# A change to a kernel

A Trainium2 kernel in raw Bass. Each change is traced through the code before it is run; then its result is given, and at the end why.

## The inputs

From the reference program:

~~~python
kernel_name = 'mk_seq_preln_d2_jaxref_r8_4b84d8'
~~~

The reference program's inputs, by name, type and shape:

~~~text
L0_attn_in_features: float32 [16, 256, 128]
L0_attn_Wq: float32 [128, 128]
L0_attn_Wk: float32 [128, 128]
L0_attn_Wv: float32 [128, 128]
L0_attn_Wo: float32 [128, 128]
L0_ffn_router_w: float32 [128, 8]
L0_ffn_router_b: float32 [8]
L0_ffn_w1: float32 [8, 128, 512]
L0_ffn_b1: float32 [8, 512]
L0_ffn_w2: float32 [8, 512, 128]
L0_ffn_b2: float32 [8, 128]
L1_attn_wq: float32 [64, 128]
L1_attn_wk: float32 [64, 128]
L1_attn_wv: float32 [64, 128]
L1_attn_wo: float32 [128, 64]
L1_ffn_w_gate: float32 [128, 8]
L1_ffn_b_gate: float32 [8]
L1_ffn_W1: float32 [8, 128, 512]
L1_ffn_b1: float32 [8, 512]
L1_ffn_W2: float32 [8, 512, 128]
L1_ffn_b2: float32 [8, 128]
~~~

## The kernel

This version passes the check below. Parts that the changes do not touch are left out, as marked.

~~~python
import concourse.bass as bass
from concourse import mybir
from concourse.alu_op_type import AluOpType as ALU
from contextlib import ExitStack
F32 = mybir.dt.float32
BF16 = mybir.dt.bfloat16
I32 = mybir.dt.int32
ACT = mybir.ActivationFunctionType
AX = mybir.AxisListType
P = 128
NSEQ, S, D = 16, 256, 128
TPS = S // P
NT = NSEQ * TPS
H, DH = 16, 8
# ... lines 15 to 17 left out
E = 8
ROUTED = ((0, 6), (6, 8), (14, 8))
LATE = 22
HANDED = 4
YRING = 8
KS = NPART * NPART * DH
KM = KS + NPART
MASKED = -1e30
def counts(value):
    return not isinstance(value, int) or value > 0
def value(eng, v):
    return v if isinstance(v, int) else eng.to_reg(v)
def load_pack(nc, sp, t, dram, w):
    sp.dma_start(t["wpack0"][:, :, 0:PK], dram[f"wpack{w}"]).then_inc(t["packs_loaded"], 16)
    sp.dma_start(t["wpack0"][:, :, PK:PK + D], dram[f"b2r{w}"].unsqueeze(0).to_broadcast([P, E, D])).then_inc(t["packs_loaded"], 16)
def head_of(u, j):
    return 8 * (u // 2) + 2 * j + u % 2
def scatter_rows(nc, t, scattered, k, i):
    nc.gpsimd.indirect_dma_start(out=t["queue0"], out_offset=bass.IndirectOffsetOnAxis(ap=t["rseats"][:, k, i:i + 1], axis=0),
                                 in_=t["rxr"][:, i, k, :], in_offset=None).then_inc(scattered, 16)
def causal_attention(nc, t, dram, scratch):
    NU = 12
    NB = 4
    LEAD = 3
    EARLY = LEAD * TPS
    WR, LD = 1, NPART + NPART * NPART
    x, mean, rstd = t["x"], t["mean"], t["rstd"]
    with ExitStack() as ctx:
        def sb(name, shape, dt):
            return ctx.enter_context(nc.sbuf_tensor(name, shape, dt))
        def sem(name):
            return ctx.enter_context(nc.semaphore(name))
# ... lines 50 to 56 stand in the diff
        mres = sb("mres", [P, TPS, H], F32)
        mpad = sb("mpad", [P, TPS, P], BF16)
        mparts = mpad[:, :, 0:NPART * H].rearrange("p s (a h) -> p s a h", h=H)
        mT = sb("mT", [NPART * H, S], BF16)
        pT = [sb(f"pT{u}", [P, 3 * 512], F32) for u in range(NQ)]
        oT = [sb(f"oT{i}", [P, NQ // 2, S], F32) for i in range(2)]
        rcp = sb("rcp", [P, TPS, H], F32)
        on = sb("on", [P, TPS, D], F32)
        turn = sb("turn", [P, NQ], F32)
        onT = sb("onT", [D, S], F32)
        rxr, rseats, top, filled, cst = t["rxr"], t["rseats"], t["top"], t["filled"], t["cst"]
        rxrT = [sb(f"rxrT{i}", [D, 512], F32) for i in range(2)]
        rlg, rcand, rl2, rcmax = sb("rlg", [P, 8, E], F32), sb("rcand", [P, 8, E], F32), sb("rl2", [P, 8, E], F32), sb("rcmax", [P, 8], F32)
        rpick, rplace, rposf = sb("rpick", [P, 17, E], BF16), sb("rplace", [P, 16, E], F32), sb("rposf", [P, 16], F32)
        qst, kst, vaug = t["qst"], t["kst"], t["vaug"]
        ident, identb = t["ident"], t["identb"]
        max_ps = ctx.enter_context(nc.psum_tensor("max_ps", [P, 2, 512], F32))
        sc_ps = ctx.enter_context(nc.psum_tensor("sc_ps", [P, 3, 512], F32))
        av_ps = ctx.enter_context(nc.psum_tensor("av_ps", [P, 512], F32))
        mix_ps = ctx.enter_context(nc.psum_tensor("mix_ps", [P, 2, 512], F32))
        xn_ready, xnT_done, xnT_ready = sem("xn_ready"), sem("xnT_done"), sem("xnT_ready")
        qk_done, part1_ready, resid_ready = sem("qk_done"), sem("part1_ready"), sem("resid_ready")
        part2_ready, parts_ready = sem("part2_ready"), sem("parts_ready")
        parts_stored = [sem(f"parts_stored{i}") for i in range(2)]
        stack_loaded = [sem(f"stack_loaded{i}") for i in range(NB)]
        def transfers(c, r, n, k):
            return (c + (n - r)) * (k * 16 // n)
        unit_done, unit_reduced = sem("unit_done"), sem("unit_reduced")
        msplit, mparts_ready = sem("msplit"), sem("mparts_ready")
        mT_done, mT_ready, mrows_loaded = sem("mT_done"), sem("mT_ready"), sem("mrows_loaded")
        v_done, v_ready = sem("v_done"), sem("v_ready")
        scores_done, probs_ready, probs_causal, av_done, oT_ready = sem("scores_done"), sem("probs_ready"), sem("probs_causal"), sem("av_done"), sem("oT_ready")
        o_done, rcp_ready, on_ready = sem("o_done"), sem("rcp_ready"), sem("on_ready")
        onT_done, onT_ready, out_done, x_added = sem("onT_done"), sem("onT_ready"), sem("out_done"), sem("x_added")
        stats_done = sem("stats_done")
# ... lines 92 to 98 stand in the diff
        r_lg_done, r_lg_read, r_picked, r_ranked = sem("r_lg_done"), sem("r_lg_read"), sem("r_picked"), sem("r_ranked")
        r_rank_read, r_seated, scattered = sem("r_rank_read"), sem("r_seated"), t["scattered"]
        def stage(b):
            return (b // 4 - 1, "ABCD"[b % 4]) if b >= 4 else (-1, "")
        def half(g, h):
            first, n = ROUTED[g]
            return (first, 4) if h == 0 else (first + 4, n - 4)
        def bank_of(c):
            return 1 - c % 2 if isinstance(c, int) and c < LEAD else 1
        def v_bank(c):
            return 0 if isinstance(c, int) and c == 0 else 1
        def unit_heads(k):
            return (0, 4 * k, 4) if k < 4 else (1, 2 * (k - 4), 2)
        block = ctx.enter_context(nc.Block(no_gpsimd_drain=True))
        def stack_free(eng, c, r, shifted):
            stored, read = transfers(c, r % 2, 2, WR), NQ * (c - 3)
            eng.wait_ge(parts_stored[r % 2], stored)
            if counts(shifted):
                eng.wait_ge(mrows_loaded, shifted * 16)
            if counts(read):
                eng.wait_ge(scores_done, read)
        def load_keys(eng, c, r):
            for i in range(NPART):
                rows = slice(NPART * i * DH, NPART * (i + 1) * DH)
                eng.dma_start(kst[r][rows, :, :], scratch[r % 2][1].rearrange("a d h s -> (a d) (h s)")).then_inc(stack_loaded[r], 16)
        def load_queries(eng, c, r):
            for i in range(NPART):
                for a in range(NPART):
                    rows = slice((NPART * i + a) * DH, (NPART * i + a + 1) * DH)
                    eng.dma_start(qst[r][rows, :, :], scratch[r % 2][0, i].rearrange("d h s -> d (h s)")).then_inc(stack_loaded[r], 16)
        def run(eng, body, prologue, tail):
            prologue()
            for b in range(NSEQ):
                body(b, b % NB, s1=b + LEAD < NSEQ, s2=b + 1 < NSEQ, s4=b > 0)
            tail(NSEQ - 1, (NSEQ - 1) % NB)
        @block.tensor
        def _(pe):
            def transpose_x(c, r, normed):
                pe.wait_ge(xn_ready, c + 1)
                if counts(normed):
                    pe.wait_ge(on_ready, normed * 2)
                if isinstance(c, int) and c == 0:
                    pe.wait_ge(ident_ready, 2)
                before = c - 1 if isinstance(c, int) and c < LEAD else c
                if counts(before):
                    pe.wait_ge(resid_ready, before)
                for s in range(TPS):
                    last = nc.tensor.transpose(mix_ps[:, bank_of(c), s * P:(s + 1) * P], xn[:, s, :], ident[:])
                last.then_inc(xnT_done, 1)
            def turn_rows(b, g, h, pair):
                first, n = half(g, h)
                i = first + 2 * pair
                if 2 * pair >= n:
                    return
                bank = 1 - pair
                pe.wait_ge(r_xr_ready, i + 2)
                pe.wait_ge(on_ready, 2 * b)
                if bank == 1:
                    pe.wait_ge(resid_ready, min(b + LEAD, NSEQ))
                for k in range(2):
                    last = nc.tensor.transpose(mix_ps[:, bank, S + k * P:S + (k + 1) * P], rxr[:, i + k, 0, 0:D], ident[:])
                last.then_inc(r_xrT_done, 1)
            def turned(b):
                g, at = stage(b)
                return sum(half(g, at == "C")) // 2 if at in ("B", "C") else 0
            def logits(b, g, h):
                first, n = half(g, h)
                pe.wait_ge(r_xrT_ready, turned(b))
                pe.wait_ge(consts_loaded, 16 * 10)
                for k in range(n):
                    last = nc.tensor.matmul(mix_ps[:, 0, k * E:(k + 1) * E], rxrT[h][:, k * P:(k + 1) * P], t["wr0"][:],
                                            start=True, stop=True)
                last.then_inc(r_lg_done, 1)
            def rank(g):
                J = 2 * ROUTED[g][1]
                pe.wait_ge(r_picked, g + 1)
                out = mix_ps[:, 0, 0:(J + 1) * E].rearrange("p (j e) -> p j e", e=E)
                nc.tensor.matmul(out.rearrange("p j e -> p (j e)"), t["before"][:], rpick[:, 0:J + 1, :].rearrange("p j e -> p (j e)"),
                                 start=True, stop=False, skip_group_check=True)
                for j in range(J):
                    last = nc.tensor.matmul(out[:, j + 1:J + 1, :], t["onesb"][:],
                                            rpick[:, j:j + 1, :].to_broadcast([P, J - j, E]), start=False, stop=(j == J - 1),
                                            skip_group_check=True)
                last.then_inc(r_ranked, 1)
            def project_qk(c, r):
                g, at = stage(c - LEAD)
                if at in ("B", "C"):
                    pe.wait_ge(r_xrT_ready, half(g, at == "C")[0] // 2 + 1)
                pe.wait_ge(xnT_ready, c + 1)
                if isinstance(c, int) and c == 0:
                    pe.wait_ge(wqk_loaded, 32)
                nc.tensor.matmul(mix_ps[:, bank_of(c), 0:S], t["wq0"][:], xnT[r][:], start=True, stop=True)
                nc.tensor.matmul(mix_ps[:, bank_of(c), S:2 * S], t["wk0"][:], xnT[r][:], start=True, stop=True).then_inc(qk_done, 1)
            def project_v(c, r, normed, projected):
                if turned(c - 1):
                    pe.wait_ge(r_xrT_ready, turned(c - 1))
                pe.wait_ge(xnT_ready, c + 1)
# ... lines 196 to 246 left out
            def values(c, r, u):
                if u == 0:
                    pe.wait_ge(v_ready, 2 * (c + 1))
                pe.wait_ge(probs_causal, c * NQ + u + 1)
                if u == 0 and counts(c):
                    pe.wait_ge(oT_ready, c)
                col = (u // 2) * S
                for j in range(4):
                    nc.tensor.matmul(av_ps[32 * j:32 * j + 32, col:col + S], vaug[r % 2][:, 0, head_of(u, j), :], pT[u][:, j * S:(j + 1) * S],
                                     start=(u % 2 == 0), stop=False, tile_position=(0, 32 * j), skip_group_check=True)
                for j in range(4):
                    last = nc.tensor.matmul(av_ps[32 * j:32 * j + 32, col + P:col + S], vaug[r % 2][:, 1, head_of(u, j), :],
                                            pT[u][:, 4 * S + j * P:4 * S + (j + 1) * P], start=False, stop=(u % 2 == 1),
                                            tile_position=(0, 32 * j), skip_group_check=True)
                last.then_inc(av_done, 1)
# ... lines 262 to 270 left out
            def t_v(c):
                return c + 2 if not isinstance(c, int) else min(c + 2, NSEQ)
            def transpose_on(c):
                pe.wait_ge(on_ready, 2 * (c + 1))
                for s in range(TPS):
                    last = nc.tensor.transpose(mix_ps[:, 0, s * P:(s + 1) * P], on[:, s, :], ident[:])
                last.then_inc(onT_done, 1)
            def project_out(c):
                if turned(c + 1):
                    pe.wait_ge(r_xrT_ready, turned(c + 1))
                pe.wait_ge(onT_ready, c + 1)
                for s in range(TPS):
                    last = nc.tensor.matmul(mix_ps[:, 0, S + s * P:S + (s + 1) * P], onT[:, s * P:(s + 1) * P],
                                            t["wo0"][:], start=True, stop=True)
                last.then_inc(out_done, 1)
            def prologue():
                transpose_x(0, 0, 0)
                transpose_x(1, 1, 0)
                project_qk(0, 0)
                project_qk(1, 1)
                transpose_x(2, 2, 0)
                project_qk(2, 2)
                project_v(0, 0, 0, 2)
                pe.wait_ge(ident_ready, 3)
                for k in range(NU):
                    unit(0, 0, k)
                transpose_max(0)
            def body(b, r, s1=True, s2=True, s4=True):
                before, after, later = (r - 1) % NB, (r + 1) % NB, (r + LEAD) % NB
                projected = b + LEAD + 1 if s1 else NSEQ
                g, at = stage(b)
                def next_units(*ks):
                    if s2:
# ... lines 304 to 329 stand in the diff
                if s1:
# ... lines 331 to 338 stand in the diff
                if s4:
                    project_out(b - 1)
                if at == "B":
                    logits(b, g, 0)
                if at == "C":
                    logits(b, g, 1)
# ... lines 345 to 355 stand in the diff
            run(pe, body, prologue, tail)
        @block.scalar
        def _(act):
            def copy_xT(c, r):
                act.wait_ge(xnT_done, c + 1)
                if counts(c - NB + 1):
                    act.wait_ge(v_done, c - NB + 1)
# ... lines 363 to 368 stand in the diff
                    act.wait_ge(parts_stored[r % 2], transfers(c - 2, r % 2, 2, WR))
                nc.scalar.copy(parts[r % 2][:, :, 0, :], mix_ps[:, bank_of(c), :].rearrange("p (w s) -> p w s", w=2)).then_inc(part1_ready, 1)
            def copy_mT(c, r):
                act.wait_ge(mT_done, c + 1)
                if counts(c * 16):
                    act.wait_ge(mrows_loaded, c * 16)
                nc.scalar.copy(mT[:], max_ps[:, 0, :].bitcast(BF16)[0:NPART * H, 0:S]).then_inc(mT_ready, 1)
            def exp(c, u):
                act.wait_ge(scores_done, c * NQ + u + 1)
                if counts((c - 1) * NQ + u + 1):
                    act.wait_ge(av_done, (c - 1) * NQ + u + 1)
                nc.scalar.activation(pT[u][:], sc_ps[:].rearrange("p a s -> p (a s)"), ACT.Exp,
                                     scale=float(DH) ** -0.5).then_inc(probs_ready, 1)
            def take_oT(c, r):
                act.wait_ge(av_done, NQ * (c + 1))
                nc.scalar.copy(oT[r % 2][:].rearrange("p u s -> p (u s)"), av_ps[:]).then_inc(oT_ready, 1)
            def copy_onT(c):
                act.wait_ge(onT_done, c + 1)
                if counts(c):
                    act.wait_ge(out_done, c)
                nc.scalar.copy(onT[:], mix_ps[:, 0, 0:S]).then_inc(onT_ready, 1)
            def route_deviations(g):
                first, n = ROUTED[g]
                act.wait_ge(r_var_ready, g + 1)
                nc.scalar.activation(ntmp[:, 4, first:first + n], ntmp[:, 3, first:first + n], ACT.Sqrt, bias=t["eps"][:]).then_inc(r_std_ready, 1)
                nc.scalar.activation(idle[:], t["eps"][:], ACT.Exp)
            def take_rows(g, h, pair):
                first, n = half(g, h)
                i = first + 2 * pair
                if 2 * pair >= n:
                    return
                act.wait_ge(r_xrT_done, i // 2 + 1)
# ... lines 401 to 408 left out
                act.wait_ge(v_done, c + 1)
                if counts(NQ * (c - 1)):
                    act.wait_ge(av_done, NQ * (c - 1))
                pairs = vaug[r % 2][:].rearrange("p s (g i) w -> p (s g) i w", i=2)
                for i in range(2):
                    nc.scalar.copy(pairs[:, :, i, (DH + 1) * i:(DH + 1) * i + DH],
                                   mix_ps[:, v_bank(c), 0:S].rearrange("p (g i d) -> p g i d", i=2, d=DH)[:, :, i, :]).then_inc(v_ready, 1)
            def standard_deviations(n, tiles):
                act.wait_ge(var_ready, n)
                nc.scalar.activation(ntmp[:, 4, tiles], ntmp[:, 3, tiles], ACT.Sqrt, bias=t["eps"][:]).then_inc(std_ready, 1)
            def prologue():
                act.wait_ge(eps_ready, 1)
                nc.scalar.activation(idle[:], t["eps"][:], ACT.Sqrt)
                act.wait_ge(ones_ready, 1)
                for c in range(NB):
                    act.dma_start(kst[c][KS:KM, :, :].rearrange("a h s -> a (h s)").rearrange("a (n k) -> a n k", k=P),
                                  ones_row[:].unsqueeze(1).to_broadcast([NPART, H * S // P, P])).then_inc(ones_loaded, 16)
                standard_deviations(1, slice(0, EARLY))
                copy_xT(0, 0)
                copy_xT(1, 1)
                first_part(0, 0)
                first_part(1, 1)
                copy_xT(2, 2)
                stack_free(act, 0, 0, 0)
                load_queries(act, 0, 0)
                act.wait_ge(vaug_ready, 6)
                take_v(0, 0)
                first_part(2, 2)
                standard_deviations(2, slice(EARLY, NT))
                copy_mT(0, 0)
            def body(b, r, s1=True, s2=True, s4=True):
# ... lines 440 to 445 stand in the diff
                    second_rows(g, 0)
                if at == "C":
                    second_rows(g, 1)
                exp(b, 0)
                if s1:
                    copy_xT(b + LEAD, (r + LEAD) % NB)
                if at == "B":
                    take_rows(g, 0, 0)
                if at == "C":
                    take_rows(g, 1, 0)
                if s4:
                    copy_onT(b - 1)
                exp(b, 1)
                if at == "B":
                    take_rows(g, 0, 1)
                if at == "C":
                    take_rows(g, 1, 1)
                if s1:
                    first_part(b + LEAD, (r + LEAD) % NB)
                exp(b, 2)
                exp(b, 3)
                if s2:
                    take_v(b + 1, (r + 1) % NB)
                    copy_mT(b + 1, (r + 1) % NB)
            def tail(b, r):
                take_oT(b, r)
                copy_onT(b)
            run(act, body, prologue, tail)
        @block.vector
        def _(dve):
            def token_stats(first, end, closes):
                for i in range(first, end):
                    last = nc.vector.bn_stats(stats[:, i, :], x[:, i, :])
                if closes:
                    last.then_inc(scaling, 1)
            def scales(n, first, end):
                ts = slice(first, end)
                me, m2e, mo, m2o = stats[:, ts, 1], stats[:, ts, 2], stats[:, ts, 4], stats[:, ts, 5]
                dve.wait_ge(scaling, 4 * n - 3)
                nc.vector.tensor_tensor(mean[:, ts], me, mo, ALU.add)
                nc.vector.tensor_tensor(ntmp[:, 0, ts], me, mo, ALU.subtract)
                nc.vector.tensor_tensor(ntmp[:, 1, ts], m2e, m2o, ALU.add).then_inc(scaling, 1)
                dve.wait_ge(scaling, 4 * n - 2)
                nc.vector.tensor_scalar(mean[:, ts], mean[:, ts], 0.5, None, ALU.mult)
                nc.vector.scalar_tensor_tensor(out=ntmp[:, 2, ts], in0=ntmp[:, 0, ts], scalar=0.25, in1=ntmp[:, 0, ts],
                                               op0=ALU.mult, op1=ALU.mult).then_inc(scaling, 1)
                dve.wait_ge(scaling, 4 * n - 1)
                nc.vector.scalar_tensor_tensor(out=ntmp[:, 3, ts], in0=ntmp[:, 1, ts], scalar=1.0 / D, in1=ntmp[:, 2, ts],
                                               op0=ALU.mult, op1=ALU.add).then_inc(var_ready, 1)
                dve.wait_ge(std_ready, n)
                nc.vector.reciprocal(rstd[:, ts], ntmp[:, 4, ts]).then_inc(scaling, 1)
                dve.wait_ge(scaling, 4 * n)
            def normalise(c):
                if counts(c):
                    dve.wait_ge(xnT_done, c)
                for s in range(TPS):
                    i = c * TPS + s
                    last = nc.vector.tensor_scalar(xn[:, s, :], x[:, bass.ds(i, 1), :].rearrange("p a d -> p (a d)"),
                                                   mean[:, bass.ds(i, 1)], rstd[:, bass.ds(i, 1)], ALU.subtract, ALU.mult)
                last.then_inc(xn_ready, 1)
# ... lines 506 to 561 left out
            def route_scales(g):
# ... lines 563 to 566 left out
                dve.wait_ge(xn_ready, (first + n) // TPS)
                nc.vector.tensor_tensor(mean[:, ts], me, mo, ALU.add)
                nc.vector.tensor_tensor(ntmp[:, 0, ts], me, mo, ALU.subtract)
                link(nc.vector.tensor_tensor(ntmp[:, 1, ts], m2e, m2o, ALU.add))
                nc.vector.tensor_scalar(mean[:, ts], mean[:, ts], 0.5, None, ALU.mult)
# ... lines 572 to 575 left out
            def route_inverse(g):
                first, n = ROUTED[g]
                dve.wait_ge(r_std_ready, g + 1)
                link(nc.vector.reciprocal(rstd[:, first:first + n], ntmp[:, 4, first:first + n]))
            def route_rows(g, lo, hi):
                first, n = ROUTED[g]
                for i in range(first + lo, first + min(hi, n)):
                    nc.vector.tensor_scalar(rxr[:, i, 0, 0:D], x[:, i, :], mean[:, i:i + 1], rstd[:, i:i + 1],
# ... lines 584 to 627 left out
                link(nc.vector.tensor_tensor(rplace[:, 0:J, :], rplace[:, 0:J, :], rpick[:, 0:J, :], ALU.mult))
                link(nc.vector.reduce_sum(rposf[:, 0:J], rplace[:, 0:J, :], axis=AX.X))
                nc.vector.tensor_copy(rseats[:, :, first:first + n], rposf[:, 0:J].rearrange("p (k t) -> p k t", k=2)).then_inc(r_seated, 1)
                dve.wait_ge(r_seated, g + 1)
            def take_constants():
                dve.wait_ge(consts_loaded, 16 * 10)
                nc.vector.tensor_copy(t["before"][:], t["tri"][:, 0:P])
                nc.vector.tensor_copy(t["onesb"][:], t["tri"][:, P:2 * P])
                nc.vector.tensor_copy(rxr[:, :, :, D:D + 1].bitcast(I32).rearrange("p t k a -> p t (k a)"), t["ids"][:])
                nc.vector.memset(rpick[:], 0.0)
                o = E + NTHR + n_tiles(2)
                link(nc.vector.tensor_copy(filled[:], cst[:, o:o + E]))
            def prologue():
                nc.vector.memset(t["eps"][:], EPS).then_inc(eps_ready, 1)
                nc.vector.memset(mpad[:], 0.0)
                for va in vaug:
                    nc.vector.memset(va[:], 0.0).then_inc(vaug_ready, 1)
                dve.wait_ge(vaug_ready, 2)
                for va in vaug:
                    for i in range(2):
                        nc.vector.memset(va[:].rearrange("p s (g i) w -> p (s g) i w", i=2)[:, :, i, (DH + 1) * i + DH:(DH + 1) * i + DH + 1], 1.0).then_inc(vaug_ready, 1)
                dve.wait_ge(x_early, 16)
                token_stats(0, EARLY, 1)
                scales(1, 0, EARLY)
                normalise(0)
                normalise(1)
                residual(0, 0)
                normalise(2)
                residual(1, 1)
                dve.wait_ge(x_rest, 16)
                token_stats(EARLY, (EARLY + NT) // 2, 0)
# ... lines 659 to 664 stand in the diff
                for k in range(NU):
                    reduce_unit(0, k)
                split_max(0)
            def body(b, r, s1=True, s2=True, s4=True):
                def next_units(*ks):
                    if s2:
                        for k in ks:
                            reduce_unit(b + 1, k)
                g, at = stage(b)
                if b == 1:
# ... lines 675 to 682 stand in the diff
                next_units(2, 3, 4, 5)
                if at == "A" and g:
                    seat(g - 1)
                if at == "D":
                    first_top(g)
                next_units(6)
                if at == "A":
                    route_inverse(g)
                    route_rows(g, 0, 1)
                if at == "B":
                    route_rows(g, 4, 6)
                if at == "D":
                    first_pick(g)
                next_units(7)
                if s1:
                    residual(b + LEAD, (r + LEAD) % NB)
                if at == "A":
                    route_rows(g, 1, 2)
                if at == "D":
                    second_top(g)
                next_units(8)
                if at == "A":
                    route_rows(g, 2, 4)
                if at == "B":
                    route_rows(g, 6, 8)
                if at == "D":
                    second_pick(g)
                next_units(9, 10, 11)
                if s2:
                    split_max(b + 1)
                if at == "B":
                    take_logits(g, 0)
                if at == "C":
                    take_logits(g, 1)
                if b == NSEQ - 1:
# ... lines 718 to 722 left out
                if s4:
# ... lines 724 to 730 left out
        def _(pool):
# ... lines 732 to 753 left out
            def prologue():
# ... lines 755 to 764 left out
                for c in range(LEAD):
                    other_parts(c, c)
            def body(b, r, s1=True, s2=True, s4=True):
# ... lines 768 to 775 left out
                if s1:
                    other_parts(b + LEAD, (r + LEAD) % NB)
                drop_future(b, 3)
                if at in ("A", "B", "C") and g:
# ... lines 780 to 786 left out
        def _(sp):
# ... lines 788 to 803 left out
            def prologue():
                xv = dram["x"].rearrange("(t p) d -> p t d", p=P)
                sp.dma_start(x[:, 0:EARLY, :], xv[:, 0:EARLY, :]).then_inc(x_early, 16)
                for name in ("wq0", "wk0"):
                    sp.dma_start(t[name][:], dram[name]).then_inc(wqk_loaded, 16)
                sp.dma_start(x[:, EARLY:NT, :], xv[:, EARLY:NT, :]).then_inc(x_rest, 16)
# ... lines 810 to 824 left out
            def body(b, r, s1=True, s2=True, s4=True):
                if s1:
                    store_parts(b + LEAD, (r + LEAD) % NB)
                if s2:
                    load_rows(b + 1, (r + 1) % NB)
                if b == NSEQ - 2:
                    sp.wait_ge(scores_done, NQ * b)
                    load_pack(nc, sp, t, dram, 0)
                if s1:
                    load_stack(b + LEAD, (r + LEAD) % NB, b + 2)
# ... lines 835 to 837 left out
CAP = NT * P
# ... lines 839 to 843 left out
def n_tiles(slots):
    return 2 * (((slots * NT * P - E) // RT + E + 1) // 2)
# ... lines 846 to 949 left out
def experts(nc, t, dram, ys):
    GT = NT - LATE
# ... lines 952 to 955 left out
    SLOTS = NSEQ + 4
    ts = slice(LATE, NT)
    pads, tidx, ident, wpack = t["pads"], t["tidx"], t["ident"], t["wpack0"]
    queue = (t["queue0"], t["queue1"])
    x, mean, rstd, stats, ntmp, top, filled, cst = (t[n] for n in ("x", "mean", "rstd", "stats", "ntmp", "top", "filled", "cst"))
# ... lines 961 to 964 left out
    with ExitStack() as ctx:
        def sb(name, shape, dt=F32):
            return ctx.enter_context(nc.sbuf_tensor(f"{name}_e", shape, dt))
        def ring(name, shape, n=2, dt=F32):
            return [sb(f"{name}{i}", shape, dt) for i in range(n)]
        def ps(name, shape):
            return ctx.enter_context(nc.psum_tensor(f"{name}_e", shape, F32))
        def sem(name):
            return ctx.enter_context(nc.semaphore(f"{name}_e"))
# ... lines 974 to 976 left out
        back = sb("back", [P, 2, LATE, D])
        flat = back[:].rearrange("p k t d -> p (k t d)")
        xrT = [flat[:, h * 4 * P:(h + 1) * 4 * P] for h in range(3)]
        lg1, cand1, l2 = (sb(n, [P, GT, E]) for n in ("lg1", "cand1", "l2"))
        cmax1, pick1 = sb("cmax1", [P, GT]), sb("pick1", [P, J + 1, E], BF16)
        place1, posf1, gtmp = sb("place1", [P, J, E]), sb("posf1", [P, J]), sb("gtmp", [P, 3, NT])
        AT, B, BT, centre, wrc = sb("AT", [D, D]), sb("B", [D, WL]), sb("BT", [D, D]), sb("centre", [D, D]), sb("wrc", [D, E])
        xn, xnT = ring("xn", [P, TPS, D]), ring("xnT", [D, S])
        g_sb, t1, m_sb = ring("g", [D, D]), ring("t1", [D, D]), ring("m", [D, WL + E])
        shift, turn = sb("shift", [P, NT]), sb("turn", [P, 2 * len(LATER) + 1])
        terms, lg, gexp, gsum = sb("terms", [P, NT, 2 * E]), sb("lg", [P, NT, E]), sb("gexp", [P, 8, E]), sb("gsum", [P, 8])
        cand, cmax = sb("cand", [P, 8, E]), sb("cmax", [P, 8])
        pick, place, posf = sb("pick", [P, 9, E], BF16), sb("place", [P, 8, E]), sb("posf", [P, 8])
# ... lines 990 to 996 left out
        xt_loaded = [sem(f"xt_loaded{i}") for i in range(XRING)]
        y_stored = t["y_stored"]
        xT_done, xT_ready, w_ready, go_ready, biased = sem("xT_done"), sem("xT_ready"), sem("w_ready"), sem("go_ready"), sem("biased")
        h_done, hT_ready, y_done, y_ready, step = sem("h_done"), sem("hT_ready"), sem("y_done"), sem("y_ready"), sem("step")
        var1_ready, std1_ready = sem("var1_ready"), sem("std1_ready")
        xr1_ready, both_ready, xrT_done, xrT_ready = sem("xr1_ready"), sem("both_ready"), sem("xrT_done"), sem("xrT_ready")
        lg1_done, picked1, ranked1, seated1, gate1_exp = sem("lg1_done"), sem("picked1"), sem("ranked1"), sem("seated1"), sem("gate1_exp")
        weighed, added, combined = sem("weighed"), sem("added"), sem("combined")
        var_ready, std_ready, shift_ready = sem("var_ready"), sem("std_ready"), sem("shift_ready")
        centre_ready, ab_done, ab_ready = sem("centre_ready"), sem("ab_done"), sem("ab_ready")
        xn_ready, g_done, xg_ready, t1_done, t1_ready = sem("xn_ready"), sem("g_done"), sem("xg_ready"), sem("t1_done"), sem("t1_ready")
        m_done, m_ready, o_done, x_added = sem("m_done"), sem("m_ready"), sem("o_done"), sem("x_added")
        xr_ready, picked, ranked, seated = sem("xr_ready"), sem("picked"), sem("ranked"), sem("seated")
        gate_in, gate_exp, gated = sem("gate_in"), sem("gate_exp"), sem("gated")
# ... lines 1011 to 1041 left out
        def _(pool):
            last_place = [pool.to_reg(2 * NT * P - 1), pool.to_reg(NT * P - 1)]
# ... lines 1044 to 1097 left out
        def _(sp):
# ... lines 1099 to 1133 left out
            def load_back(c):
                first, n = PIECES[c]
                if c == FIRST_PIECES:
                    sp.wait_ge(combined, NT - LATE)
# ... lines 1138 to 1161 left out
        def _(dve):
# ... lines 1163 to 1194 left out
            def late_scales():
                me, m2e, mo, m2o = (stats[:, ts, k] for k in (1, 2, 4, 5))
                nc.vector.tensor_tensor(mean[:, ts], me, mo, ALU.add)
                nc.vector.tensor_tensor(ntmp[:, 0, ts], me, mo, ALU.subtract)
                link(nc.vector.tensor_tensor(ntmp[:, 1, ts], m2e, m2o, ALU.add))
                nc.vector.tensor_scalar(mean[:, ts], mean[:, ts], 0.5, None, ALU.mult)
# ... lines 1201 to 1204 left out
            def late_rows():
                dve.wait_ge(std1_ready, 1)
                link(nc.vector.reciprocal(rstd[:, ts], ntmp[:, 4, ts]))
                for i in range(LATE, NT):
                    nc.vector.tensor_scalar(rxr[:, i, 0, 0:D], x[:, i, :], mean[:, i:i + 1], rstd[:, i:i + 1],
# ... lines 1210 to 1248 left out
            def scales(first, n):
                tt = slice(first, first + n)
                me, m2e, mo, m2o = stats[:, tt, 1], stats[:, tt, 2], stats[:, tt, 4], stats[:, tt, 5]
                nc.vector.tensor_tensor(mean[:, tt], me, mo, ALU.add)
                nc.vector.tensor_tensor(ntmp[:, 0, tt], me, mo, ALU.subtract)
                link(nc.vector.tensor_tensor(ntmp[:, 1, tt], m2e, m2o, ALU.add))
                nc.vector.tensor_scalar(mean[:, tt], mean[:, tt], 0.5, None, ALU.mult)
                link(nc.vector.scalar_tensor_tensor(out=ntmp[:, 2, tt], in0=ntmp[:, 0, tt], scalar=0.25, in1=ntmp[:, 0, tt],
                                                    op0=ALU.mult, op1=ALU.mult))
                nc.vector.scalar_tensor_tensor(out=ntmp[:, 3, tt], in0=ntmp[:, 1, tt], scalar=1.0 / D, in1=ntmp[:, 2, tt],
                                               op0=ALU.mult, op1=ALU.add).then_inc(var_ready, 1)
            def inverse(n, first, k):
                dve.wait_ge(std_ready, n + 1)
                link(nc.vector.reciprocal(rstd[:, first:first + k], ntmp[:, 4, first:first + k]))
            def normalise(i):
                if i >= 2:
                    dve.wait_ge(g_done, i - 1)
                for s in range(TPS):
                    j = i * TPS + s
                    last = nc.vector.tensor_scalar(xn[i % 2][:, s, :], x[:, j, :], mean[:, j:j + 1], rstd[:, j:j + 1], ALU.subtract, ALU.mult)
                last.then_inc(xn_ready, 1)
# ... lines 1270 to 1281 left out
            def choose(g):
# ... lines 1283 to 1285 left out
                nc.vector.scalar_tensor_tensor(out=shift[:, tt], in0=mean[:, tt], scalar=-1.0, in1=rstd[:, tt],
                                               op0=ALU.mult, op1=ALU.mult).then_inc(shift_ready, 1)
                link(nc.vector.tensor_tensor(src, src, over_e(rstd[:, tt]), ALU.mult))
# ... lines 1289 to 1317 left out
            def slot(i):
# ... lines 1319 to 1321 left out
                if i + 1 < NSEQ:
                    normalise(i + 1)
# ... lines 1324 to 1332 left out
                if 0 <= i - 1 < NSEQ:
                    last = add_x(i - 1)
                    if i in routed:
                        link(last)
                        dve.wait_ge(xn_ready, i)
# ... lines 1338 to 1343 left out
            def first_work(i):
# ... lines 1345 to 1375 left out
                if i == SLOT - 1:
                    combine_rows(2)
                    inverse(0, 0, TPS * SCALED[0][1])
                    normalise(0)
# ... lines 1380 to 1427 left out
        def _(act):
# ... lines 1429 to 1433 left out
            def relu(i):
# ... lines 1435 to 1437 left out
                for s in range(2):
                    act.wait_ge(h_done, i * 2 + s + 1)
                    for c in range(FC):
                        last = nc.scalar.activation(hT[i % 2][:, s, c, :], h_ps[h_bank(i)][:, s, c * RT:(c + 1) * RT],
                                                    ACT.Relu, bias=wb[i % 4][:, s, FF + c:FF + c + 1])
# ... lines 1443 to 1452 left out
            def take_products():
                act.wait_ge(ab_done, 1)
                nc.scalar.copy(AT[:], l_ps[:, 0:D])
                nc.scalar.mul(B[:, 0:D], l_ps[:, D:2 * D], (3.0 / DL) ** 0.5)
# ... lines 1457 to 1460 left out
            def take_router():
                act.wait_ge(ab_done, 2)
                nc.scalar.copy(B[:, D:WL], l_ps[:, 3 * D + E:3 * D + 2 * E]).then_inc(ab_ready, 1)
# ... lines 1464 to 1467 left out
            def deviations(n, first, k):
                act.wait_ge(var_ready, n + 1)
                nc.scalar.activation(ntmp[:, 4, first:first + k], ntmp[:, 3, first:first + k], ACT.Sqrt, bias=t["eps"][:]).then_inc(std_ready, 1)
# ... lines 1471 to 1486 left out
            def route_rows(h):
                g, first, n = halves[h]
                act.wait_ge(shift_ready, g + 1)
                for j in range(first, first + n):
                    nc.scalar.activation(rxr[:, j, 0, 0:D], rxr[:, j, 1, 0:D], ACT.Identity, bias=shift[:, j:j + 1], scale=rstd[:, j:j + 1]).then_inc(xr_ready, 1)
# ... lines 1492 to 1496 left out
            def slot(i):
                if i < NSEQ:
                    take_xg(i)
                if 0 <= i - 1 < NSEQ:
# ... lines 1501 to 1507 left out
                if i < NSEQ:
# ... lines 1509 to 1521 left out
            nc.scalar.activation(ntmp[:, 4, ts], ntmp[:, 3, ts], ACT.Sqrt, bias=t["eps"][:]).then_inc(std1_ready, 1)
# ... lines 1523 to 1561 left out
        def _(pe):
# ... lines 1563 to 1592 left out
            def turn_rows(h):
                first, n = CUTS[h]
                pe.wait_ge(xr1_ready, first + n)
                if h:
                    pe.wait_ge(xrT_ready, h)
                for k in range(n):
                    last = nc.tensor.transpose(l_ps[:, k * P:(k + 1) * P], rxr[:, LATE + first + k, 0, 0:D], ident[:])
                last.then_inc(xrT_done, 1)
# ... lines 1601 to 1607 left out
            def rank_late():
                pe.wait_ge(picked1, 1)
                nc.tensor.matmul(ranks1.rearrange("p j e -> p (j e)"), t["before"][:], pick1[:].rearrange("p j e -> p (j e)"),
# ... lines 1611 to 1626 left out
            def turn(i):
                pe.wait_ge(xn_ready, i + 1)
# ... lines 1629 to 1632 left out
                for s in range(TPS):
                    nc.tensor.transpose(x_ps[:, s * P:(s + 1) * P], xn[i % 2][:, s, :], ident[:])
                for s in range(TPS):
                    last = nc.tensor.matmul(g_ps, xn[i % 2][:, s, :], xn[i % 2][:, s, :], start=(s == 0), stop=(s == TPS - 1))
# ... lines 1637 to 1640 left out
            def second_product(i):
# ... lines 1642 to 1646 left out
                nc.tensor.matmul(m_ps, t1[i % 2][:], B[:], start=True, stop=True).then_inc(m_done, 1)
# ... lines 1648 to 1654 left out
            def rank(g):
# ... lines 1656 to 1662 left out
                nc.tensor.matmul(out.rearrange("p j e -> p (j e)"), t["before"][:], pick[:, 0:n + 1, :].rearrange("p j e -> p (j e)"),
# ... lines 1664 to 1668 left out
            def slot_begin(i):
                if i < NSEQ:
                    turn(i)
                if 0 <= i - 1 < NSEQ:
                    second_product(i - 1)
            def slot_end(i):
                if i < NSEQ:
                    first_product(i)
                if 0 <= i - 1 < NSEQ:
# ... lines 1678 to 1681 left out
            for i in range(NI1 + 1):
# ... lines 1683 to 1696 left out
                if i == 0:
                    turn_rows(0)
                    turn_rows(1)
                if i == 1:
                    turn_rows(2)
# ... lines 1702 to 1723 left out
def program(nc, dram):
    ys = nc.dram_tensor("expert_rows", (2 * NT * P, D), F32).ap()
    scratch = [nc.dram_tensor(f"parts_scratch{i}", (2, NPART, DH, H, S), BF16).ap() for i in range(2)]
    with ExitStack() as ctx:
# ... lines 1728 to 1736 left out
        alloc(ctx, ("x", [P, NT, D], F32), ("stats", [P, NT, 6], F32), ("mean", [P, NT], F32), ("rstd", [P, NT], F32),
              ("ntmp", [P, 5, NT], F32), ("eps", [P, 1], F32), ("ident", [P, P], F32), ("identb", [P, P], BF16),
              ("wr0", [D, E], F32), ("br0", [P, E], F32), ("wr1", [D, E], F32), ("br1", [P, E], F32),
              ("cst", [P, NCST], F32), ("ids", [P, NT, 2], I32), ("tri", [P, 2 * P], F32), ("before", [P, P], BF16), ("onesb", [P, P], BF16),
              ("wq1", [DL, D], F32), ("wkv1", [DL, 2 * D], F32), ("wo1", [DL, D], F32),
              ("gates", [P, 2, NT], F32), ("pads", [P, 2 * NIT], I32), ("tidx", [P, 2, 2 * NIT], I32), ("tails", [P, E], I32), ("nothing", [P, 2 * (D + 1)], F32),
              ("rxr", [P, NT, 2, D + 1], F32), ("rseats", [P, 2, NT], mybir.dt.uint32), ("top", [P, 2, NT], F32), ("filled", [P, E], F32), ("wpack0", [P, E, PK + D], F32))
# ... lines 1744 to 1755 left out
def kernel(**inputs):
# ... lines 1757 to 1774 left out
    arrays = {
        "x": lay(x.reshape(NT * P, D)),
# ... lines 1777 to 1786 left out
        "ids": lay(_np.arange(2)[None, None, :] * (NT * P) + _np.arange(NT)[None, :, None] * P + _np.arange(P)[:, None, None]).astype(_np.int32),
# ... lines 1788 to 1790 left out
    dram["out"] = nc.dram_tensor("out_x", (NT * P, D), F32, kind="ExternalOutput").ap()
# ... lines 1792 to 1794 left out
~~~

## The check

Each version is built for the chip and then run in the instruction-level simulator with its race detector on. The run must end, and the outputs must be finite and agree with the reference within bounds. A version can fail by a data race, a semaphore race, a deadlock, NaN or inf, wrong values, a read of memory that it has not written, or a refusal by the build. The simulator fills memory that was never written with NaN and refuses most reads of bytes that still belong to an earlier tile.

## Change 1, to the kernel above

~~~diff
--- before.py
+++ after.py
@@ -50,7 +50,7 @@
         xn = sb("xn", [P, TPS, D], F32)
         xnT = [sb(f"xnT{i}", [D, S], F32) for i in range(NB)]
         parts = [sb(f"parts{i}", [P, 2, NPART, S], BF16) for i in range(2)]
-        idle = sb("idle", [P, 1], F32)
+        idle, offset = sb("idle", [P, 1], F32), sb("offset", [P, NT], F32)
         resid = sb("resid", [P, 2, S], F32)
         ones_row = sb("ones_row", [NPART, P], BF16)
         mx = sb("mx", [P, TPS, H], F32)
@@ -92,7 +92,7 @@
         x_early, x_rest, wqk_loaded, wvo_loaded, consts_loaded = sem("x_early"), sem("x_rest"), sem("wqk_loaded"), sem("wvo_loaded"), sem("consts_loaded")
         blank, ident_ready, ones_ready, vaug_ready, eps_ready = sem("blank"), sem("ident_ready"), sem("ones_ready"), sem("vaug_ready"), sem("eps_ready")
         ones_loaded = sem("ones_loaded")
-        scaling, var_ready, std_ready = sem("scaling"), sem("var_ready"), sem("std_ready")
+        scaling, var_ready, std_ready, offset_ready = sem("scaling"), sem("var_ready"), sem("std_ready"), sem("offset_ready")
         stats, ntmp = t["stats"], t["ntmp"]
         r_step, r_var_ready, r_std_ready, r_xr_ready = sem("r_step"), sem("r_var_ready"), sem("r_std_ready"), sem("r_xr_ready")
         r_xrT_done, r_xrT_ready, r_both_ready = sem("r_xrT_done"), sem("r_xrT_ready"), sem("r_both_ready")
@@ -304,26 +304,23 @@
                         for k in ks:
                             unit(b + 1, after, k)
                 if s4:
-                    values(b - 1, before, 3)
                     transpose_max(b)
                 next_units(0, 1)
                 if s4:
                     transpose_o(b - 1, before)
                 next_units(2, 3)
+                if s1:
+                    transpose_x(b + LEAD, later, b)
+                if s4:
+                    transpose_on(b - 1)
                 scores(b, r, 0)
                 next_units(4)
                 if at == "B":
                     turn_rows(b, g, 0, 0)
+                    turn_rows(b, g, 0, 1)
                 if at == "C":
                     turn_rows(b, g, 1, 0)
-                if s1:
-                    transpose_x(b + LEAD, later, b)
-                if at == "B":
-                    turn_rows(b, g, 0, 1)
-                if at == "C":
                     turn_rows(b, g, 1, 1)
-                if s4:
-                    transpose_on(b - 1)
                 next_units(5)
                 scores(b, r, 1)
                 next_units(6)
@@ -331,8 +328,8 @@
                     project_qk(b + LEAD, later)
                 next_units(7)
                 scores(b, r, 2)
+                next_units(8)
                 values(b, r, 0)
-                next_units(8)
                 values(b, r, 1)
                 scores(b, r, 3)
                 next_units(9, 10)
@@ -345,11 +342,11 @@
                 if at == "D":
                     rank(g)
                 next_units(11)
-                values(b, r, 2)
                 if s2:
                     project_v(b + 1, after, b, projected)
+                values(b, r, 2)
+                values(b, r, 3)
             def tail(b, r):
-                values(b, r, 3)
                 transpose_o(b, r)
                 transpose_on(b)
                 project_out(b)
@@ -363,6 +360,13 @@
                 if counts(c - NB + 1):
                     act.wait_ge(qk_done, c - NB + 1)
                 nc.scalar.copy(xnT[r][:], mix_ps[:, bank_of(c), 0:S]).then_inc(xnT_ready, 1)
+            def normalise(c):
+                act.wait_ge(offset_ready, 1)
+                act.wait_ge(xnT_done, c)
+                for s in range(TPS):
+                    i = c * TPS + s
+                    last = nc.scalar.activation(xn[:, s, :], x[:, i, :], ACT.Identity, bias=offset[:, i:i + 1], scale=rstd[:, i:i + 1])
+                last.then_inc(xn_ready, 1)
             def first_part(c, r):
                 act.wait_ge(qk_done, c + 1)
                 if counts(c - 1):
@@ -440,6 +444,8 @@
                 g, at = stage(b)
                 if s4:
                     take_oT(b - 1, (r - 1) % NB)
+                if s1:
+                    normalise(b + LEAD)
                 if at == "A":
                     route_deviations(g)
                 if at == "B":
@@ -659,6 +665,8 @@
                 residual(2, 2)
                 token_stats((EARLY + NT) // 2, NT, 1)
                 scales(2, EARLY, NT)
+                nc.vector.scalar_tensor_tensor(out=offset[:, EARLY:NT], in0=mean[:, EARLY:NT], scalar=-1.0, in1=rstd[:, EARLY:NT],
+                                               op0=ALU.mult, op1=ALU.mult).then_inc(offset_ready, 1)
                 nc.vector.memset(t["nothing"][:], 0.0)
                 nc.vector.memset(t["pads"][:], 0.0)
                 nc.vector.memset(t["tables"][-1][:], 0.0)
@@ -675,8 +683,6 @@
                     take_constants()
                 if at == "A":
                     route_scales(g)
-                if s1:
-                    normalise(b + LEAD)
                 next_units(0, 1)
                 if s4:
                     normalise_o(b - 1)
~~~

### Trace

**1. Hunks in order.**
- Allocation: adds `offset` [P, NT] F32 (128 bytes per partition) and the semaphore `offset_ready`.
- PE body, first part: `values(b-1,3)` leaves the head. `transpose_x(b+3)` (mix bank 1, columns 0:256) and `transpose_on(b-1)` (bank 0, columns 0:256) move ahead of `scores(b,0)`. Both `turn_rows` now come after them (pair 0 in bank 1, pair 1 in bank 0, columns 256:512).
- PE body, later: unit 8 goes before `values(b,0)`. `project_v(b+1)` goes before `values(b,2)`, and `values(b,3)` closes the body.
- ACT: a new `normalise(c)` writes `xn` and increments `xn_ready`. It is called after `take_oT`.
- DVE: the prologue makes `offset[:, 6:32]`. The body loses `normalise(b+3)` and its `xnT_done` wait.

**2. Is `offset` complete before its first reader?** The first ACT call is b=0, c=3, i=6,7, and EARLY = 3·2 = 6, so the slice EARLY:NT covers it. The last is b=12, c=15, i=30,31. DVE runs `scales(2, EARLY, NT)`, which ends in `dve.wait_ge(scaling, 8)` and so covers `mean` and `rstd`. The `offset` instruction then increments `offset_ready`, and ACT waits for 1. The result x·rstd + (−mean·rstd) equals (x−mean)·rstd. Scale and bias are [P,1] fp32 SBUF operands, which ScalarE accepts.

**3. Does ACT overwrite `xn` while PE reads it?** At b=0 the wait is `xnT_done` ≥ 3, meaning chunks 0..2 are transposed. At b=7 it is 10 and at b=12 it is 15. Each covers the previous reader of the single buffer.

**4. Two engines now increment `xn_ready`. Can a wait mix them?** DVE supplies 1..3. ACT's first increment follows `xnT_done` 3, which follows PE's `xn_ready` 3. Later increments all come from ACT in order. Every count has one possible source.

**5. Are `rstd` and `x` rewritten under ACT?** `route_scales` waits for `xn_ready` (first+n)//2: 3 at b=4, 7 at b=8, 11 at b=12. By then ACT has finished the tiles 0..5, 6..13 and 14..21 respectively. `offset` is never rewritten, so the changed `mean` does no harm. The `x` residual write of chunk c follows its `xn_ready` through PE's attention chain.

**6. Does the moved `values(b,3)` deadlock?** It waits for `probs_causal` 4b+4. ACT reaches `exp(b,3)` after `first_part(b+3)`, whose `project_qk` PE issued earlier. Pool reaches `drop_future(b,3)` after `other_parts(b+3)`, which rests on the same projection. ACT's next stop, `take_v(b+1)`, needs `v_done` b+2, and `project_v(b+1)` now comes before `values(b,2)`. `copy_mT(b+1)` needs `transpose_max(b+1)` from the next PE body, and no `values` of body b needs that copy. At b=15 there is no `project_v`, values 2 and 3 run, and the tail's `transpose_o` follows. No cycle appears.

**7. Does the earlier `transpose_x` deadlock?** It needs `xn_ready` b+4. ACT reaches that after `copy_mT(b)` (fed by `transpose_max(b)` at the body's head) and `take_oT(b-1)` (fed by `values(b-1,3)` in the previous body). It also needs `on_ready` 2b, for which DVE needs units 0,1 and `transpose_o(b-1)`, both issued before. `resid_ready` b+3 comes from the previous body. No ACT step on that path needs `scores(b,0)`.

**8. Is bank 1 columns 0:256 free for `transpose_x`?** The last reader is `take_v(b)` on ACT in body b−1, apart from DVE's `normalise_o(b-1)`, whose `on_ready` 2b PE also waits for. ACT then does `take_oT(b-1)` and `normalise(b+3)`, whose `xn_ready` PE waits for. That closes it.

**9. Who reads bank 1 while `turn_rows` pair 0 writes it?** Take b=5: stage B, g=0, chunk 8. PE now runs `transpose_x(8)` and increments `xnT_done` to 9, then `transpose_on(4)`, `scores(5,0)`, unit 4 and `turn_rows(5,0,0,0)`. The last writes `mix_ps[:, 1, S:...]`, all 128 partitions, columns 256:512. ACT runs `exp(5,0)`, then `copy_xT(8)`, which reads `mix_ps[:, 1, 0:S]` once `xnT_done` is 9. The columns are disjoint; the bank and quadrants are the same.

**10. Does a wait order those two?** `turn_rows` waits for `r_xr_ready` 2, `on_ready` 10 and `resid_ready` 8. All three come from DVE on earlier work. `xnT_ready` is not among them; PE first waits for it in `project_qk`, after units 5 and 6 and `scores(b,1)`. In the other direction, ACT's `copy_xT(8)` needs only `xnT_done` 9, which fires before `turn_rows`, and `scores_done` 21 through `exp(5,0)`, also before it. `take_rows`, which waits for `r_xrT_done`, comes after the copy. The waits of unit 4 are not printed; its visible partner is DVE's `reduce_unit`.

**11. Did the old order close this?** Yes. Pair 0 was transposed before `transpose_x`, so `xnT_done` also covered the bank 1 row write. Pair 1 came before `transpose_on`, so `onT_done` covered the bank 0 row write. The new order loses both.

**12. The bank 0 twin.** `transpose_on(4)` raises `onT_done` to 5. PE later runs `turn_rows(5,0,0,1)` into bank 0, columns 256:512. ACT's `take_rows(0,0,0)` waits only for the first pair, then `copy_onT(4)` reads bank 0, columns 0:256. Pair 1 waits for `r_xr_ready` 4 and `on_ready` 10, neither of which is the copy. Stages B and C of each group repeat this (b = 5, 6, 9, 10, 13, 14, where the half has that pair).

**13. Does disjointness of columns help?** The Trainium skill's PSUM page says TensorE writing and ScalarE reading one bank and quadrant at once is a collision even at disjoint columns, and asks for a semaphore guard by bank × quadrant. Here `exp` of 1536 columns may delay the copy past the transposes on one schedule, but no semaphore forces that.

**14. Weighing.** Values, NaN and deadlock show no fault. The new ACT normalisation is closed by `xnT_done`, `offset_ready` and the `xn_ready` wait in `route_scales`. What remains is the unordered PE write against the ACT read of mix bank 1, first at b=5, and then the bank 0 pair. The forecast is a PSUM bank conflict. The doubt is whether the detector reports disjoint columns when their times happen not to overlap.

Verdict before the run: it fails with a data race (chance of passing: 36 in 100).

### Result

The version failed with a data race.

~~~text
PsumBankConflict: PSUM bank conflict (core 0): Activation READ(mix_ps) and the earlier PE WRITE(mix_ps) both use PSUM bank 7, partitions 0-31, and nothing orders them: the earlier instruction is PE instruction #713 and engine Activation is only synchronized with PE instructions through #708.
Prior Instruction I-995 :  PE Matmult out=[dt.float32@mix_ps_set+896:[[1024, 128], [1, 128]]] in=[dt.float32@ident_set:[[128, 128], [1, 128]], dt.float32@rxr_set+258:[[8256, 128], [1, 128]]] start_tensor_calc=True stop_tensor_calc=True is_transpose=True tile_size=(128, 128) tile_position=(0, 0)  update:S[r_xrT_done]++1
Current Instruction I-3022 : ACT TensorCopy wait:S[qk_done]>=5 out=[dt.float32@xnT0_set:[[256, 128], [1, 256]]] in=[dt.float32@mix_ps_set+512:[[1024, 128], [1, 256]]]  update:S[xnT_ready]++1
~~~

## Trying a fix

Steps 9 to 11 found this: PE #713 is the second transpose of `turn_rows(5, 0, 0, 0)` (`rxr` tile 1, `mix_ps` offset 896), and `qk_done` >= 5 with `xnT0` marks `copy_xT(8)`. Step 12's bank 0 twin is mended too, by restoring each covering order.

~~~diff
--- before.py
+++ after.py
@@ -310,16 +310,18 @@
                     transpose_o(b - 1, before)
                 next_units(2, 3)
+                if at == "B":
+                    turn_rows(b, g, 0, 0)
+                if at == "C":
+                    turn_rows(b, g, 1, 0)
                 if s1:
                     transpose_x(b + LEAD, later, b)
+                if at == "B":
+                    turn_rows(b, g, 0, 1)
+                if at == "C":
+                    turn_rows(b, g, 1, 1)
                 if s4:
                     transpose_on(b - 1)
                 scores(b, r, 0)
                 next_units(4)
-                if at == "B":
-                    turn_rows(b, g, 0, 0)
-                    turn_rows(b, g, 0, 1)
-                if at == "C":
-                    turn_rows(b, g, 1, 0)
-                    turn_rows(b, g, 1, 1)
                 next_units(5)
                 scores(b, r, 1)
~~~

`xnT_done` again follows the bank 1 row write and `onT_done` the bank 0 one, so both copies are covered. Both transposes stay ahead of `scores(b, 0)`. The row transposes now run earlier, but their rows come from the previous body, and `on_ready` 2b with `transpose_o` covers earlier DVE and ACT reads. Left-out waits and a hidden second fault from the moved `project_v` or ACT `normalise` remain the risk; a pass is likely. Chance of passing: 80 in 100.

The patched version passed the check.

The pass confirms that the restored order satisfies the check; the patched version was not run on a chip. It cures the fault: the releasing increments again follow the row writes. Each bank's half was not tested alone. The claim that "`on_ready` 2b with `transpose_o`" covers earlier reads leans on left-out lines of `transpose_o`. Given up is the change's place for `turn_rows`; both early transposes stay ahead of `scores(b, 0)`.

## Why change 1 failed

The deciding rule, applied by the message and stated by the Trainium skill's PSUM page, is that two engines on one bank and quadrant need ordering even at disjoint columns. Before the change, PE's program order put each row write ahead of the increment that released the copy. On a chip an overlap in time raises an error and can corrupt the read; a run where the two do not overlap would escape it (not run).

The trace in hindsight. The forecast was right, and steps 9 to 11 decided it.

Step 5 is wrong in "By then ACT has finished the tiles 0..5": DVE's prologue normalises chunks 0..2, and ACT begins at tile 6. Step 8 is wrong for b=0 in "The last reader is `take_v(b)` on ACT in body b−1": no such body exists, `v_bank(0)` is 0, and ACT's last reader of bank 1 is `first_part(2, 2)`, still ahead of `normalise(3)`. Step 10 is wrong in "`copy_xT(8)` needs only `xnT_done` 9": the copy also waits for `v_done` 5 and `qk_done` 5. Both come from earlier PE bodies and do not cover the row transposes.

The result settles step 14's doubt: disjoint columns are reported from missing order. By the printed waits, step 12's bank 0 pair is a second gap that the message does not name; part of `take_rows` is left out, and no run showed this pair alone. The patched version closes it by putting pair 1 ahead of `transpose_on`. The waits of unit 4 were left out; for the bank 1 pair, the message's "nothing orders them" settles that they give no order.

To carry over. When PE writes that share a PSUM bank are reordered, check whether the semaphore releasing another engine's read is still incremented after every write to that bank in the quadrants it reads, including writes to other columns, or whether the later write waits for that read.
